# A change to a kernel

A Trainium2 kernel in Tile. Each change is traced through the code before it is run; then its result is given, and at the end why.

## The inputs

From the reference program:

~~~python
kernel_name = 'mk_adj_resnorm_d2_adj_64_d89787'
def setup_inputs(seed: int = 0):
    np.random.seed(seed)
    _w = jnp.asarray
    def _rec_inputs():
        import jax
        import jax.numpy as jnp
        _gk = jax.random.key(seed)
        x = -0.0002928 + 1 * jax.random.normal(jax.random.fold_in(_gk, 1), (8, 2048, 64), jnp.float32)
        _a = jax.random.bernoulli(jax.random.fold_in(_gk, 2), 0.00195312, (2048, 2048))
        _a = jnp.logical_or(_a, jnp.swapaxes(_a, -1, -2))
        _a = jnp.logical_or(_a, jnp.eye(2048, dtype=bool))
        _af = _a.astype(jnp.float32)
        _af = _af / jnp.maximum(_af.sum(-1, keepdims=True), 1.0)
        adj = _af
        return x, adj
    x, adj = _rec_inputs()
    def _L0_gnn_setup():
        import jax, jax.numpy as jnp
        import numpy as np
        key = jax.random.key(seed)
        ks = jax.random.split(key, 5)
        B, N, IN, OUT, K, D = (32, 2048, 64, 64, 3, 16)
        x = jax.random.normal(ks[0], (B, N, IN), dtype=jnp.float32)
        A = jax.random.uniform(ks[1], (N, N), dtype=jnp.float32)
        A = A / jnp.sum(A, axis=-1, keepdims=True)
        embedding = jax.random.normal(ks[2], (N, D), dtype=jnp.float32) * 0.3
        weight = jax.random.normal(ks[3], (D, K, IN, OUT), dtype=jnp.float32) * 0.1
        bias = jax.random.normal(ks[4], (D, OUT), dtype=jnp.float32) * 0.1
        return {'x': x, 'A': A, 'embedding': embedding, 'weight': weight, 'bias': bias}
    _L0_gnn_all = _L0_gnn_setup()
    _L0_gnn_in = {k: v for k, v in _L0_gnn_all.items() if k in ('embedding', 'weight', 'bias', )}
    del _L0_gnn_all
    def _L1_gnn_setup():
        import jax, jax.numpy as jnp
        import numpy as np
        B, N, IN_SIZE, K, OUT = (32, 2048, 64, 2, 64)
        NUM_MATRICES = 2 * K + 1
        key = jax.random.key(seed)
        k1, k2, k3, k4 = jax.random.split(key, 4)
        inputs_and_state = jax.random.normal(k1, (B, N, IN_SIZE), dtype=jnp.float32)
        support0 = jax.random.uniform(k2, (N, N), dtype=jnp.float32) / N
        support1 = jax.random.uniform(k3, (N, N), dtype=jnp.float32) / N
        fan_in, fan_out = (IN_SIZE * NUM_MATRICES, OUT)
        std = 1.414 * np.sqrt(2.0 / (fan_in + fan_out))
        weight = jax.random.normal(k4, (fan_in, fan_out), dtype=jnp.float32) * std
        bias = jnp.zeros((OUT,), dtype=jnp.float32)
        return {'inputs_and_state': inputs_and_state, 'support0': support0, 'support1': support1, 'weight': weight, 'bias': bias}
    _L1_gnn_all = _L1_gnn_setup()
    _L1_gnn_in = {k: v for k, v in _L1_gnn_all.items() if k in ('weight', 'bias', )}
    del _L1_gnn_all
    return {
        "x": x,
        "adj": adj,
        "L0_gnn_embedding": _L0_gnn_in["embedding"],
        "L0_gnn_weight": _L0_gnn_in["weight"],
        "L0_gnn_bias": _L0_gnn_in["bias"],
        "L1_gnn_weight": _L1_gnn_in["weight"],
        "L1_gnn_bias": _L1_gnn_in["bias"],
    }
~~~

## The kernel

This version passes the check below. Parts that the changes do not touch are left out, as marked.

~~~python
from contextlib import ExitStack
import concourse.bass as bass
import concourse.tile as tile
from concourse import mybir
from concourse.masks import make_identity
from concourse._compat import with_exitstack
F32 = mybir.dt.float32
F32R = mybir.dt.float32r
I32 = mybir.dt.int32
AF = mybir.ActivationFunctionType
ALU = mybir.AluOpType
AX = mybir.AxisListType
PSUM = bass.MemoryType.PSUM
P = 128
B, N, C = 8, 2048, 64
NT = N // P
D = 16
# ... lines 18 to 25 stand in the diff
    h, j = divmod(t, NT // 2)
    return adj[h, :, :, j * P : (j + 1) * P].rearrange("k m n -> m k n")
@with_exitstack
def pattern(
    ctx: ExitStack,
    tc: tile.TileContext,
    x: bass.AP,
    xT: bass.AP,
    adj: bass.AP,
    diag: bass.AP,
    rcols: bass.AP,
    bias: bass.AP,
    pack: bass.AP,
    w0: bass.AP,
    out: bass.AP,
    flag: bass.AP,
):
    nc = tc.nc
    def pool(stack, name, bufs, **kw):
        return stack.enter_context(tc.tile_pool(name=name, bufs=bufs, **kw))
    keep = pool(ctx, "fkeep", 1)
    work = pool(ctx, "fwork", 2)
# ... lines 48 to 56 stand in the diff
    work2 = pool(layer0, "fwork2", 2)
    def bank(name):
        return psum.tile([P, 2, 512], F32, tag="ps", name=name)
    z0 = [z0pool.tile([P, B * C], F32, tag=f"z0_{k}", name=f"z0_{k}") for k in range(NT)]
    z1 = keep.tile([P, NT, B * C], F32, tag="z1", name="z1")
    z2 = keep.tile([P, NT, B * C], F32, tag="z2", name="z2")
    z = [z0, [z1[:, t, :] for t in range(NT)], [z2[:, t, :] for t in range(NT)]]
    def bc(s, t):
# ... lines 65 to 75 stand in the diff
    ebias = const.tile([P, NT, C], F32, tag="ebias", name="ebias")
    w = [const.tile([P, D, C], F32, tag=f"w{k}", name=f"w{k}") for k in range(3)]
    v = const.tile([P, 3, C], F32, tag="v", name="v")
# ... lines 79 to 88 stand in the diff
        nc.vector.memset(idle, 0.0)
        for _ in range(WARM):
            nc.tensor.matmul(pb[0][:, 0, :], lhsT=idle[:, :P], rhs=idle[:, P:], start=True, stop=True)
        nc.vector.memset(eps, EPS)
        nc.vector.memset(part, 1.0 / C)
        make_identity(nc, ident)
        for j in range(4):
            for g in range(4):
                q = slice(32 * g, 32 * g + D)
                nc.tensor.matmul(
                    pb[g // 2][:, g % 2, j * C : (j + 1) * C], lhsT=eT[q, j * P : (j + 1) * P], rhs=b0_sb[q],
                    start=True, stop=True, tile_position=(32 * g, 0),
                )
        for h in range(2):
# ... lines 103 to 183 stand in the diff
                nc.tensor.transpose(pt[:, h, j * C : (j + 1) * C], src[q, 2 * j * C : 2 * (j + 1) * C], ident[q, q])
        tt = work2.tile([P, B // 2, P], F32, tag=tag, name=tag)
        nc.scalar.copy(
            tt.rearrange("p j (h n) -> p h j n", h=2), pt[:, :, : B // 2 * C].rearrange("p h (j n) -> p h j n", n=C)
        )
        return tt
    def wide(c):
# ... lines 191 to 197 stand in the diff
        nc.scalar.activation(sd, ss, AF.Sqrt, bias=eps, scale=1.0 / C)
        r0 = col("ln_r0")
        nc.vector.reciprocal(r0, sd)
        q = col("ln_q")
        nc.vector.scalar_tensor_tensor(q, r0, -0.5, r0, ALU.mult, ALU.mult)
        nc.vector.tensor_tensor(q, q, va, ALU.mult)
        r = col("ln_r")
        nc.vector.scalar_tensor_tensor(r, q, 1.5, r0, ALU.add, ALU.mult)
        return r
    def square_sums(src, to):
        sq = work.tile([P, B, C], F32, tag="ln_sq", name="sq")
        nc.scalar.activation(sq, src, AF.Square)
        nc.vector.tensor_reduce(to, sq, AX.X, ALU.add)
    def layernorm(src):
        s = work.tile([P, B], F32, tag="ln_s", name="s")
        nc.vector.tensor_reduce(s, src, AX.X, ALU.add)
        nc.vector.tensor_tensor(s, s, part, ALU.mult)
        xc = xcpool.tile([P, B, C], F32, tag="ln_xc", name="xc")
        nc.gpsimd.tensor_tensor(xc, src, wide(s), ALU.subtract)
        ss = work.tile([P, B], F32, tag="ln_ss", name="ss")
        square_sums(xc, ss)
        nc.gpsimd.tensor_tensor(xc, xc, wide(rsqrt(ss)), ALU.mult)
        return xc
    def store(t, r):
        got = xcpool.tile([P, B, C], F32, tag="ln_xc", name="got")
        nc.gpsimd.tensor_tensor(got, bc(2, t), wide(r), ALU.mult)
        nc.scalar.dma_start(out=out[t], in_=got)
    def mix0(t, tt, between):
        acc = work.tile([P, B, C], F32, tag="acc", name="acc")
        for g in range(2):
            part = acc[:, 4 * g : 4 * g + 4, :]
            nc.gpsimd.tensor_tensor(
                part.rearrange("p (j i) c -> p j i c", j=2),
                bc(0, t)[:, 4 * g : 4 * g + 4, :].rearrange("p (i j) c -> p j i c", j=2),
# ... lines 232 to 238 stand in the diff
                for i in range(2):
                    for k in range(3):
                        for j in range(2):
                            q = slice(j * C, (j + 1) * C)
                            nc.tensor.matmul(
                                pm[:, j, i], lhsT=tt[k][q, 2 * g + i, :], rhs=w[k][q, ds, :],
                                start=(k == 0), stop=(k == 2),
                            )
                for d in range(DG):
                    dd = dg * DG + d
                    nc.vector.scalar_tensor_tensor(
# ... lines 250 to 258 stand in the diff
                    nc.tensor.matmul(
                        pm[:, j, i * 3 * C : (i + 1) * 3 * C], lhsT=hT[q, 2 * g + i, :], rhs=v[q],
                        start=True, stop=True,
                    )
            got = pm[:, :, : 6 * C].rearrange("p j (i k c) -> p j i k c", i=2, k=3)
            bs = slice(4 * g, 4 * g + 4)
            for s in range(2):
                nc.scalar.copy(bc(s, t)[:, bs, :].rearrange("p (i j) c -> p j i c", j=2), got[:, :, :, 2 - s, :])
            nc.vector.tensor_tensor(
                bc(2, t)[:, bs, :].rearrange("p (i j) c -> p j i c", j=2), got[:, :, :, 0, :],
# ... lines 269 to 362 stand in the diff
            if t + 1 < NT:
                done["tt"] = operands(t + 1)
        new = t, mix0(t, tt, between)
        tt = done.get("tt")
# ... lines 367 to 375 stand in the diff
        return c
    def check():
        zeros = work.tile([P, NT], F32, tag="zeros", name="zeros")
        nc.vector.tensor_scalar(zeros, rcol, 0.0, None, ALU.is_equal)
        bad = work.tile([P, 1], F32, tag="bad", name="bad")
        nc.vector.tensor_tensor(bad, count("n_nz", nonzero), count("n_eq", equal), ALU.not_equal)
        nc.vector.tensor_add(bad, bad, count("n_0", zeros))
        ones = work.tile([P, 1], F32, tag="ones", name="ones")
        nc.vector.memset(ones, 1.0)
# ... lines 385 to 417 stand in the diff
            for i in range(8):
                k = 8 * c + i
                add_block([a], s[:, i, :], hls[k], k == 0, k == NT - 1)
# ... lines 421 to 427 stand in the diff
            if t == 11:
                late_values["scales"] = rsqrt(sums.rearrange("p t b -> p (t b)"))
# ... lines 430 to 442 stand in the diff
@with_exitstack
def general(
    ctx: ExitStack,
    tc: tile.TileContext,
    x: bass.AP,
    adj: bass.AP,
    bias: bass.AP,
    pack: bass.AP,
    w0: bass.AP,
    out: bass.AP,
):
    nc = tc.nc
    const = ctx.enter_context(tc.tile_pool(name="const", bufs=1))
    zpool = ctx.enter_context(tc.tile_pool(name="z", bufs=1))
    work = ctx.enter_context(tc.tile_pool(name="work", bufs=2))
    apool = ctx.enter_context(tc.tile_pool(name="adj", bufs=SLOTS))
    ps_hop = ctx.enter_context(tc.tile_pool(name="ps_hop", bufs=2, space=PSUM))
    ps_tp = ctx.enter_context(tc.tile_pool(name="ps_tp", bufs=2, space=PSUM))
    ps_mix = ctx.enter_context(tc.tile_pool(name="ps_mix", bufs=2, space=PSUM))
    z = [zpool.tile([P, 2, B, C], F32, tag=f"z{t}", name=f"z{t}") for t in range(NT)]
    ident = const.tile([P, P], F32, tag="ident", name="ident")
    make_identity(nc, ident)
    emb_sb = const.tile([P, NT, D], F32, tag="emb", name="emb_sb")
    ebias = const.tile([P, NT, C], F32, tag="ebias", name="ebias")
    w = [const.tile([P, D, C], F32, tag=f"w{k}", name=f"w{k}") for k in range(3)]
    v = const.tile([P, 3, C], F32, tag="v", name="v")
    bias1 = const.tile([P, C], F32, tag="bias1", name="bias1")
    def load_constants():
        nc.gpsimd.dma_start(out=emb_sb, in_=pack[:, : NT * D].rearrange("p (t d) -> p t d", d=D))
        b0_sb = work.tile([D, C], F32, tag="ln_xc", name="b0_sb")
        nc.gpsimd.dma_start(out=b0_sb, in_=bias[0:D, N // 4 :])
        for g in range(4):
            eT = work.tile([D, N // 4], F32, tag="acc", name=f"eT{g}")
            nc.gpsimd.dma_start(out=eT, in_=bias[32 * g : 32 * g + D, : N // 4])
# ... lines 477 to 482 left out
        wl = work.tile([P, 5, C], F32, tag="ln_sq", name="wl")
        nc.gpsimd.dma_start(
            out=wl, in_=pack[:, NT * D + C :].rearrange("p (k o) -> p k o", k=5)
        )
        w24 = work.tile([P, C], F32, tag="x2", name="w24")
        nc.vector.tensor_add(w24, wl[:, 2, :], wl[:, 4, :])
        nc.vector.tensor_sub(v[:, 0, :], wl[:, 0, :], w24)
        for h in range(2):
            q = slice(h * C, (h + 1) * C)
            nc.vector.tensor_add(v[q, 0, :], v[q, 0, :], ident[q, q])
        nc.vector.tensor_add(v[:, 1, :], wl[:, 1, :], wl[:, 3, :])
        nc.vector.tensor_scalar_mul(v[:, 2, :], w24, 2.0)
        nc.gpsimd.dma_start(out=bias1, in_=pack[:, NT * D : NT * D + C])
    blocks = {}
    def load_block(t, tag):
        a = apool.tile([P, NT, P], F32, tag="a", name=f"a{t}_{tag}")
        nc.sync.dma_start(out=a, in_=rows(adj, t))
# ... lines 500 to 505 left out
    def hop(t, src, ks):
        ph = ps_hop.tile([P, B, C], F32, tag="hop", name="ph")
        for j, k in enumerate(ks):
            nc.tensor.matmul(ph, lhsT=blocks[t][:, k, :], rhs=src(k), start=(j == 0), stop=(j == NT - 1))
        return ph
    def first_sums(slabs):
        accs = [ps_hop.tile([P, B, C], F32, tag="hop", name="ph") for _ in range(2)]
        accs += [ps_tp.tile([P, B, C], F32, tag="tp", name="pt") for _ in range(2)]
        for _ in range(2):
            pm = ps_mix.tile([P, 2, B, C], F32, tag="mix", name="pm")
            accs += [pm[:, 0], pm[:, 1]]
        for k in range(NT):
            for t in range(FIRST):
                nc.tensor.matmul(
                    accs[t], lhsT=slabs[k][:, t, :], rhs=z[k][:, 0], start=(k == 0), stop=(k == NT - 1)
                )
        for t in range(FIRST):
            nc.scalar.copy(z[t][:, 1], accs[t])
    def transpose(src, tag):
        tt = work.tile([P, B // 2, P], F32, tag=tag, name=tag)
        pt = ps_tp.tile([P, B // 2, P], F32, tag="tp", name="pt")
        for j in range(B // 2):
            nc.tensor.transpose(pt[:, j, :], src[:, 2 * j : 2 * j + 2, :], ident)
        nc.scalar.copy(tt, pt)
        return tt
    def layernorm(src):
        def col(name):
            return work.tile([P, B], F32, tag=name, name=name)
        def wide(c):
            return c.unsqueeze(2).to_broadcast([P, B, C])
        s = col("ln_s")
        nc.vector.tensor_reduce(s, src, AX.X, ALU.add)
        nm = col("ln_nm")
        nc.vector.tensor_scalar_mul(nm, s, -1.0 / C)
        xc = work.tile([P, B, C], F32, tag="ln_xc", name="xc")
        nc.gpsimd.tensor_tensor(xc, src, wide(nm), ALU.add)
        sq = work.tile([P, B, C], F32, tag="ln_sq", name="sq")
        nc.scalar.activation(sq, xc, AF.Square)
        ss = col("ln_ss")
        nc.vector.tensor_reduce(ss, sq, AX.X, ALU.add)
        va = col("ln_v")
        nc.vector.tensor_scalar(va, ss, 1.0 / C, EPS, ALU.mult, ALU.add)
# ... lines 548 to 554 left out
        nc.vector.tensor_scalar(q, q, -0.5, 1.5, ALU.mult, ALU.add)
        r = col("ln_r")
        nc.vector.tensor_mul(r, r0, q)
        nc.gpsimd.tensor_tensor(xc, xc, wide(r), ALU.mult)
        return xc
    def mix0(t, tt):
        acc = work.tile([P, B, C], F32, tag="acc", name="acc")
        for g in range(2):
            part = acc[:, 4 * g : 4 * g + 4, :]
            nc.gpsimd.tensor_tensor(
                part.rearrange("p (j i) c -> p j i c", j=2),
                z[t][:, 0, 4 * g : 4 * g + 4, :].rearrange("p (i j) c -> p j i c", j=2),
                ebias[:, t : t + 1, :].unsqueeze(1).to_broadcast([P, 2, 2, C]), ALU.add,
            )
            for dg in range(D // DG):
                ds = slice(dg * DG, (dg + 1) * DG)
                pm = ps_mix.tile([P, 2, 2, DG, C], F32, tag="mix", name="pm")
                for i in range(2):
                    for k in range(3):
                        for j in range(2):
                            q = slice(j * C, (j + 1) * C)
                            nc.tensor.matmul(
                                pm[:, j, i], lhsT=tt[k][q, 2 * g + i, :], rhs=w[k][q, ds, :],
                                start=(k == 0), stop=(k == 2),
                            )
                for d in range(DG):
# ... lines 581 to 585 left out
    def project(t, h, u):
        hT = transpose(h, "hT")
        for g in range(2):
            pm = ps_mix.tile([P, 2, 512], F32, tag="mix", name="pu")
            for i in range(2):
                for j in range(2):
                    q = slice(j * C, (j + 1) * C)
                    nc.tensor.matmul(
                        pm[:, j, i * 3 * C : (i + 1) * 3 * C], lhsT=hT[q, 2 * g + i, :], rhs=v[q],
                        start=True, stop=True,
                    )
            got = pm[:, :, : 6 * C].rearrange("p j (i k c) -> p j i k c", i=2, k=3)
            bs = slice(4 * g, 4 * g + 4)
            for k in range(2):
                nc.scalar.copy(u[t][:, k, bs, :].rearrange("p (i j) c -> p j i c", j=2), got[:, :, :, 2 - k, :])
            nc.vector.tensor_tensor(
                z[t][:, 0, bs, :].rearrange("p (i j) c -> p j i c", j=2), got[:, :, :, 0, :],
                bias1.unsqueeze(1).unsqueeze(1).to_broadcast([P, 2, 2, C]), ALU.add,
            )
    ks = list(range(NT))
    with tc.tile_pool(name="slab", bufs=1) as spool:
        slabs = []
        for k in range(NT):
            nc.scalar.dma_start(out=z[k][:, 0], in_=x[k])
            slabs.append(spool.tile([P, FIRST, P], F32, tag=f"s{k}", name=f"s{k}"))
# ... lines 611 to 623 left out
    ks = order
    order = next_order(order)
    behind = mixed = None
    for i, t in enumerate(order):
# ... lines 628 to 636 left out
        if behind is not None:
            mixed = bt, mix0(bt, tt)
# ... lines 639 to 643 left out
    ks = order
# ... lines 645 to 649 left out
    ks = order
    order = next_order(order)
    for i, t in enumerate(order):
        ph = hop(t, lambda k: z[k][:, 1], ks)
        acc = work.tile([P, B, C], F32, tag="acc", name="acc")
# ... lines 655 to 657 left out
def gnn_kernel(tc, x, xT, adj, diag, rcols, bias, pack, w0, out):
    nc = tc.nc
    with tc.tile_pool(name="flag", bufs=1) as fpool:
        flag = fpool.tile([1, 1], I32, tag="flag", name="flag")
        odd = pattern(tc, x, xT, adj, diag, rcols, bias, pack, w0, out, flag)
        with tc.If(odd > 0):
            general(tc, x, adj, bias, pack, w0, out)
def kernel(x, adj, L0_gnn_embedding, L0_gnn_weight, L0_gnn_bias, L1_gnn_weight, L1_gnn_bias):
# ... lines 666 to 670 left out
    def spread(a):
        to = _np.zeros((4, 32, a.shape[2]), a.dtype)
# ... lines 673 to 676 left out
    x, adj, emb = _np.asarray(x), _np.asarray(adj), _np.asarray(L0_gnn_embedding)
# ... lines 678 to 697 left out
    args = [nc.dram_tensor(k, a.shape, mybir.dt.from_np(a.dtype), kind="ExternalInput").ap() for k, a in arrays.items()]
    args.append(nc.dram_tensor("out_0", (NT, P, B, C), F32, kind="ExternalOutput").ap())
# ... lines 700 to 702 left out
    got = r.results[0]["out_0"]
    got = got.reshape(NT, P, 2, 2, 2, C).transpose(2, 4, 3, 0, 1, 5)
    return lay(got.reshape(B, N, C))
~~~

## The check

Each version is built for the chip and then run in the instruction-level simulator with its race detector on. The run must end, and the outputs must be finite and agree with the reference within bounds. A version can fail by a data race, a semaphore race, a deadlock, NaN or inf, wrong values, a read of memory that it has not written, or a refusal by the build. The simulator fills memory that was never written with NaN and refuses most reads of bytes that still belong to an earlier tile. Tile gives a tile its slot at its first write; tiles of one tag take their slots in the order in which the code first writes them, while other ready work may be reordered; a deadlock over slots is found when the kernel is built.

## Change 1, to the kernel above

~~~diff
--- before.py
+++ after.py
@@ -18,8 +18,8 @@
 DG = 4
 EPS = 1e-5
 FIRST = 8
-HL = 3
-RAW = 6
+HL = 8
+RAW = 5
 WARM = 7
 SLOTS = 3
 def rows(adj, t):
@@ -48,9 +48,11 @@
     xcpool = pool(ctx, "fxc", 4)
     rawp = pool(ctx, "fraw", RAW)
     spool = pool(ctx, "fs", 4)
+    rowpool = pool(ctx, "frow", 1, side="right")
+    scratch = pool(ctx, "fdram", 1, space=bass.MemoryType.DRAM)
     psum = pool(ctx, "fps", 4, space=PSUM)
     hops = ctx.enter_context(ExitStack())
-    hpool = pool(hops, "fhl", HL, side="right")
+    hpool = pool(ctx, "fhl", HL, side="right")
     z0pool = pool(hops, "fz0", 1, side="right")
     layer0 = ctx.enter_context(ExitStack())
     const = pool(layer0, "fconst", 1)
@@ -65,11 +67,11 @@
         return z[s][t].rearrange("p (b c) -> p b c", c=C)
     rcol = keep.tile([P, NT], F32, tag="rcol", name="rcol")
     equal = keep.tile([P, 2 * NT], F32, tag="equal", name="equal")
-    nonzero = keep.tile([P, 3 * NT], F32, tag="nonzero", name="nonzero")
+    nonzero = keep.tile([P, 2 * NT], F32, tag="nonzero", name="nonzero")
     eps = keep.tile([P, 1], F32, tag="eps", name="eps")
     part = keep.tile([P, B], F32, tag="part", name="part")
-    rrow = const.tile([P, N], F32, tag="rrow", name="rrow")
-    ident = const.tile([P, P], F32, tag="ident", name="ident")
+    rrow = rowpool.tile([P, N], F32, tag="rrow", name="rrow")
+    ident = keep.tile([P, P], F32, tag="ident", name="ident")
     pack_sb = const.tile([P, NT * D + C], F32, tag="pack", name="pack_sb")
     emb_sb = pack_sb[:, : NT * D].rearrange("p (t d) -> p t d", d=D)
     bias1 = pack_sb[:, NT * D :]
@@ -79,10 +81,15 @@
     def load(q, to, src):
         return tc.keep_in_program_order(q.dma_start(out=to, in_=src))
     late_copies = []
+    in_order = []
+    def ordered(ins):
+        if in_order:
+            tc.keep_in_program_order(ins)
     def first_constants():
         load(nc.scalar, z[0][0], x[0].rearrange("n b c -> n (b c)"))
         bias_sb = rawp.tile([P, N // 4 + C], F32, tag="raw", name="bias_sb")
         load(nc.scalar, bias_sb, bias)
+        load(nc.scalar, rcol, rcols)
         eT, b0_sb = bias_sb[:, : N // 4], bias_sb[:, N // 4 :]
         pb = [bank("pb") for _ in range(2)]
         idle = spool.tile([P, 5 * P], mybir.dt.bfloat16, tag="s", name="idle")
@@ -103,81 +110,81 @@
             to = ebias[:, 8 * h : 8 * h + 8, :].rearrange("p (g t) c -> p g (t c)", g=2)
             late_copies.append((to, pb[h][:, :, : 4 * C]))
     wl = work2.tile([P, 5, C], F32, tag="t0", name="wl")
-    loads = [(rcol, rcols), (pack_sb, pack[:, : NT * D + C])]
-    loads += [(wl.rearrange("p k o -> p (k o)"), pack[:, NT * D + C :]), (rrow, diag.to_broadcast([P, N]))]
+    loads = [(pack_sb, pack[:, : NT * D + C]), (wl.rearrange("p k o -> p (k o)"), pack[:, NT * D + C :])]
     loads += [(w[k].rearrange("p d o -> p (d o)"), w0[k]) for k in range(3)]
+    loads += [(rrow, diag.to_broadcast([P, N]))]
     def work_out_weights():
-        nc.vector.tensor_sub(w[0], w[0], w[2])
-        nc.vector.tensor_scalar_mul(w[2], w[2], 2.0)
+        ordered(nc.vector.tensor_sub(w[0], w[0], w[2]))
+        ordered(nc.vector.tensor_scalar_mul(w[2], w[2], 2.0))
         w24 = work2.tile([P, C], F32, tag="w24", name="w24")
-        nc.vector.tensor_add(w24, wl[:, 2, :], wl[:, 4, :])
-        nc.vector.tensor_sub(v[:, 0, :], wl[:, 0, :], w24)
+        ordered(nc.vector.tensor_add(w24, wl[:, 2, :], wl[:, 4, :]))
+        ordered(nc.vector.tensor_sub(v[:, 0, :], wl[:, 0, :], w24))
         for h in range(2):
             q = slice(h * C, (h + 1) * C)
-            nc.vector.tensor_add(v[q, 0, :], v[q, 0, :], ident[q, q])
-        nc.vector.tensor_add(v[:, 1, :], wl[:, 1, :], wl[:, 3, :])
-        nc.vector.tensor_scalar_mul(v[:, 2, :], w24, 2.0)
+            ordered(nc.vector.tensor_add(v[q, 0, :], v[q, 0, :], ident[q, q]))
+        ordered(nc.vector.tensor_add(v[:, 1, :], wl[:, 1, :], wl[:, 3, :]))
+        ordered(nc.vector.tensor_scalar_mul(v[:, 2, :], w24, 2.0))
         mean = work2.tile([P, 4], F32, tag="mean", name="mean")
-        nc.vector.tensor_reduce(mean[:, :3], v, AX.X, ALU.add)
-        nc.vector.tensor_reduce(mean[:, 3:], bias1, AX.X, ALU.add)
-        nc.vector.tensor_scalar_mul(mean, mean, 1.0 / C)
-        nc.vector.tensor_tensor(v, v, mean[:, :3].unsqueeze(2).to_broadcast([P, 3, C]), ALU.subtract)
-        nc.vector.tensor_tensor(bias1, bias1, mean[:, 3:].to_broadcast([P, C]), ALU.subtract)
-    in_order = []
-    def vector(ins):
-        if in_order:
-            tc.keep_in_program_order(ins)
-    def load_slab(k, n0, width):
-        raw = rawp.tile([P, width], F32, tag="raw", name="raw")
+        ordered(nc.vector.tensor_reduce(mean[:, :3], v, AX.X, ALU.add))
+        ordered(nc.vector.tensor_reduce(mean[:, 3:], bias1, AX.X, ALU.add))
+        ordered(nc.vector.tensor_scalar_mul(mean, mean, 1.0 / C))
+        ordered(nc.vector.tensor_tensor(v, v, mean[:, :3].unsqueeze(2).to_broadcast([P, 3, C]), ALU.subtract))
+        ordered(nc.vector.tensor_tensor(bias1, bias1, mean[:, 3:].to_broadcast([P, C]), ALU.subtract))
+    def load_slab(src, shape):
+        raw = rawp.tile(shape, F32, tag="raw", name="raw")
+        load(nc.sync, raw, src)
+        return raw
+    def slab(k, n0, width):
         h, j = divmod(n0, N // 2)
-        tc.keep_in_program_order(nc.sync.dma_start(out=raw, in_=adj[h, k, :, j : j + width]))
-        return raw
+        return load_slab(adj[h, k, :, j : j + width], [P, width])
     def places(raw):
         s = spool.tile(list(raw.shape), F32R, tag="s", name="s")
-        vector(nc.vector.tensor_scalar(s, raw, 0.0, None, ALU.not_equal))
+        ordered(nc.vector.tensor_scalar(s, raw, 0.0, None, ALU.not_equal))
         return s
-    def places_equal(raw, n0, count):
-        s = spool.tile(list(raw.shape), F32R, tag="s", name="s")
-        nc.vector.scalar_tensor_tensor(
-            s, raw, 0.0, rrow[:, n0 : n0 + raw.shape[1]], ALU.add, ALU.is_equal, accum_out=count
+    def test(k, h):
+        raw = slab(k, h * HALF, HALF)
+        r, count = rrow[:, h * HALF : (h + 1) * HALF], equal[:, h * NT + k : h * NT + k + 1]
+        return lambda: ordered(
+            nc.vector.scalar_tensor_tensor(raw, raw, 0.0, r, ALU.add, ALU.is_equal, accum_out=count)
         )
-        return s
-    def places_counted(raw, count):
-        s = spool.tile(list(raw.shape), F32R, tag="s", name="s")
-        nc.vector.tensor_scalar(s, raw, 0.0, 0.0, ALU.not_equal, ALU.add, accum_out=count)
-        return s
-    def halves(src, pool=hpool, tag="hl"):
-        hl = pool.tile([P, 2, B * C], F32R, tag=tag, name="hl")
-        nc.scalar.copy(hl[:, 0], src)
-        vector(nc.vector.tensor_tensor(hl[:, 1], src, hl[:, 0], ALU.subtract))
-        return hl
+    def halves(src, to):
+        ordered(nc.scalar.copy(to[0], src))
+        ordered(nc.vector.tensor_tensor(to[1], src, to[0], ALU.subtract))
+        return to
     def add_block(accs, s, hl, first, last):
         for i, a in enumerate(accs):
             for h in range(2):
                 nc.tensor.matmul(
-                    a, lhsT=s[:, i * P : (i + 1) * P], rhs=hl[:, h],
+                    a, lhsT=s[:, i * P : (i + 1) * P], rhs=hl[h],
                     start=(first and h == 0), stop=(last and h == 1),
                 )
-    def run(steps, ahead=2):
-        got = {}
-        for i in range(-ahead, len(steps)):
-            if i + ahead < len(steps):
-                got[i + ahead] = steps[i + ahead][0]()
+    todo = []
+    def run(steps, ahead=2, far=4):
+        features, got = {}, {}
+        for i in range(-far, len(steps)):
+            if i + far < len(steps):
+                features[i + far] = steps[i + far][0]()
+            if 0 <= i + ahead < len(steps):
+                got[i + ahead] = steps[i + ahead][1]()
             if i >= 0:
-                steps[i][1](*got.pop(i))
+                steps[i][2](got.pop(i), features.pop(i))
+                for _ in range(2):
+                    if todo:
+                        todo.pop(0)()
                 yield
     def banks(n):
         pairs = [bank("acc") for _ in range(n // 2)]
         return [p[:, i] for p in pairs for i in range(2)]
-    def evict(s, t, a, on_act):
+    def evict(to, t, a, on_act):
+        r = rcol[:, t : t + 1]
         if on_act:
-            got = work.tile([P, B * C], F32, tag="acc", name="got")
-            nc.scalar.activation(got, a, AF.Copy, scale=rcol[:, t : t + 1])
-            nc.gpsimd.tensor_tensor(z[s][t], z[s][t], got, ALU.add)
+            got = work.tile(list(a.shape), F32, tag="acc", name="got")
+            ordered(nc.scalar.activation(got, a, AF.Copy, scale=r))
+            ordered(nc.gpsimd.tensor_tensor(to, to, got, ALU.add))
         else:
-            nc.vector.scalar_tensor_tensor(z[s][t], a, rcol[:, t : t + 1], z[s][t], ALU.mult, ALU.add)
-    def transpose(src, tag):
-        pt = bank("pt")
+            ordered(nc.vector.scalar_tensor_tensor(to, a, r, to, ALU.mult, ALU.add))
+    def transpose(src, tag, pt=None):
+        pt = bank("pt") if pt is None else pt
         for j in range(B // 2):
             for h in range(2):
                 q = slice(h * C, (h + 1) * C)
@@ -191,7 +198,7 @@
         return c.unsqueeze(2).to_broadcast([P, B, C])
     def rsqrt(ss):
         def col(name):
-            return work.tile(list(ss.shape), F32, tag=f"{name}{ss.shape[1]}", name=name)
+            return (work if ss.shape[1] == B else keep).tile(list(ss.shape), F32, tag=f"{name}{ss.shape[1]}", name=name)
         va = col("ln_v")
         nc.vector.scalar_tensor_tensor(va, ss, 1.0 / C, eps.to_broadcast(list(ss.shape)), ALU.mult, ALU.add)
         sd = col("ln_sd")
@@ -232,7 +239,7 @@
                 ebias[:, t : t + 1, :].unsqueeze(1).to_broadcast([P, 2, 2, C]), ALU.add,
             )
             for dg in range(D // DG):
-                if g == 1 and dg == 2:
+                if g == 1 and dg == D // DG - 1:
                     between()
                 ds = slice(dg * DG, (dg + 1) * DG)
                 pm = bank("pm").rearrange("p j (i d c) -> p j i d c", i=2, d=DG)
@@ -250,9 +257,9 @@
                         part, pm[:, :, :, d, :].rearrange("p j i c -> p (j i) c"), emb_sb[:, t, dd : dd + 1], part, ALU.mult, ALU.add
                     )
         return layernorm(acc)
-    def project(t, hT):
+    def project(t, hT, pus=None):
         for g in range(2):
-            pm = bank("pu")
+            pm = bank("pu") if pus is None else pus[g]
             for i in range(2):
                 for j in range(2):
                     q = slice(j * C, (j + 1) * C)
@@ -269,94 +276,198 @@
                 bias1.unsqueeze(1).unsqueeze(1).to_broadcast([P, 2, 2, C]), ALU.add,
             )
     HALF = N // 2
+    Q = N // 4
+    BC = B * C // 2
+    KK = NT // 2
     first_constants()
-    def hop_x(g, k):
+    sums_of = scratch.tile([KK, 2, P, 4, Q], F32, tag="sums", name="sums_of")
+    S1, S2, S4, S3 = range(4)
+    couple = []
+    def put_together(g, kk):
+        x0, x1 = couple
+        couple.clear()
+        to = z2[:, 4 * (kk % 4) : 4 * (kk % 4) + 4, :]
+        for i, (a, b, op) in enumerate((
+            (x0[:, 1], x1[:, 1], ALU.add), (to[:, S1], x0[:, 0], ALU.subtract),
+            (x1[:, 0], to[:, S2], ALU.subtract), (x0[:, 0], x0[:, 1], ALU.subtract),
+        )):
+            ordered(nc.vector.tensor_tensor(to[:, i], a, b, op))
+        ordered(nc.gpsimd.dma_start(out=sums_of[kk, g], in_=to))
+    def hop_x(g, kk, j):
+        k = kk + KK * j
+        def features():
+            if g == 0 and k > 0:
+                load(nc.sync, z[0][k], x[k].rearrange("n b c -> n (b c)"))
         def operands():
+            hl = [hpool.tile([P, B * C], F32R, tag="hl", name="hl") for _ in range(2)]
             if g == 0 and k == 0:
-                raws = [load_slab(0, j * HALF // 2, HALF // 2) for j in range(2)]
-                hl = halves(z[0][0])
-                in_order.append(True)
-                ss = [places(raw) for raw in raws]
+                s = spool.tile([P, 2, Q], F32R, tag="s", name="s")
+                raws = [load_slab(adj[h, 0, :, :Q], [P, Q]) for h in range(2)]
+                halves(z[0][0], hl)
+                for h in range(2):
+                    ordered(nc.vector.tensor_scalar(s[:, h], raws[h], 0.0, None, ALU.not_equal))
                 for to, src in late_copies:
-                    vector(nc.vector.tensor_copy(to, src))
-                in_order.clear()
-                return ss, hl
-            if g == 0:
-                load(nc.sync, z[0][k], x[k].rearrange("n b c -> n (b c)"))
-            raw = load_slab(k, g * HALF, HALF)
-            if (g or k >= 8) and loads:
-                load(nc.sync, *loads.pop(0))
-            return [places(raw)], halves(z[0][k])
-        def use(ss, hl):
-            if k == 0:
+                    ordered(nc.vector.tensor_copy(to, src))
+                return s, hl
+            raw = load_slab(adj[:, k, :, g * Q : (g + 1) * Q].rearrange("h m n -> m h n"), [P, 2, Q])
+            return places(raw), halves(z[0][k], hl)
+        def use(got, _):
+            s, hl = got
+            if kk == 0 and j == 0:
                 accs[:] = banks(8)
-            n = 8 // len(ss)
-            for j, s in enumerate(ss):
-                add_block(accs[n * j : n * (j + 1)], s, hl, k == 0, k == NT - 1)
-            if k == NT - 1:
+            last = kk == KK - 1 and j == 1
+            add_block(accs, s.rearrange("p h n -> p (h n)"), hl, kk == 0 and j == 0, last)
+            if last:
                 for i, a in enumerate(accs):
-                    t = 8 * g + i
+                    t = 4 * g + i if i < 4 else 4 * g + i + 4
                     if i % 2:
-                        nc.vector.tensor_scalar_mul(z[1][t], a, rcol[:, t : t + 1])
+                        ordered(nc.vector.tensor_scalar_mul(z[1][t], a, rcol[:, t : t + 1]))
                     else:
-                        nc.scalar.activation(z[1][t], a, AF.Copy, scale=rcol[:, t : t + 1])
-                if g == 1:
+                        ordered(nc.scalar.activation(z[1][t], a, AF.Copy, scale=rcol[:, t : t + 1]))
+            seen = work.tile([P, 2, Q], mybir.dt.bfloat16, tag="ln_sq", name="seen")
+            i = g * NT + k
+            ordered(nc.scalar.activation(seen, s, AF.Copy, accum_out=nonzero[:, i : i + 1]))
+            couple.append(s)
+            if j == 1:
+                put_together(g, kk)
+        return features, operands, use
+    M1, M6, M7, M5, M3, M2, M4 = PRODUCTS = (
+        ((0, 0), "B11", None), (S2, "T2", None), (S3, "T3", None), (S1, "T1", (1, 1)),
+        (S4, "B22", (0, 1)), ((0, 1), "B21", (0, 0)), ((1, 1), "T4", (1, 0)),
+    )
+    def seven_products(s, to, done, first=None):
+        sums, kept = [], {}
+        def sum_of_y(kk, name):
+            def quarter(half, b):
+                return z[s][kk + KK * (half - 1)][:, (b - 1) * BC : b * BC]
+            def add(to, a, b, op):
+                ordered(nc.vector.tensor_tensor(to, a, b, op))
+                return to
+            if name[0] == "B":
+                return quarter(int(name[1]), int(name[2]))
+            if name == "T2":
+                if kk % 2 == 0:
+                    tag = "acc" if kk < KK // 2 else "ln_sq"
+                    kept[kk // 2] = work.tile([P, 2, BC], F32, tag=tag, name="t2")
+                y = kept[kk // 2][:, kk % 2]
+                return add(y, add(y, quarter(2, 2), quarter(1, 2), ALU.subtract), quarter(1, 1), ALU.add)
+            y = xcpool.tile([P, BC], F32, tag="ln_xc", name="y")
+            if name == "T4":
+                return add(y, kept[kk // 2][:, kk % 2], quarter(2, 1), ALU.subtract)
+            a, b = (quarter(1, 2), quarter(1, 1)) if name == "T1" else (quarter(2, 2), quarter(1, 2))
+            return add(y, a, b, ALU.subtract)
+        def step(p, kk):
+            which, name, finished = PRODUCTS[p]
+            def features():
+                if first is not None and (p, kk) == (1, 2):
+                    first(*sums[1])
+                hl = hpool.tile([P, 2, BC], F32R, tag="hl", name="hl")
+                return halves(sum_of_y(kk, name), [hl[:, 0], hl[:, 1]])
+            def operands():
+                if isinstance(which, tuple):
+                    S = places(slab(kk + KK * which[1], which[0] * HALF, HALF))
+                else:
+                    S = spool.tile([P, 2, Q], F32, tag="s", name="s")
+                    load(nc.sync, S, sums_of[kk, :, :, which, :].rearrange("g m n -> m g n"))
+                    S = S.rearrange("p g n -> p (g n)").bitcast(F32R)
+                if s == 1 and loads:
+                    load(nc.sync, *loads.pop(0))
+                return S
+            def use(S, hl):
+                if p == 0 and kk == 0:
+                    sums.extend([bank("accT") for _ in range(2)] for _ in range(2))
+                acc = sums[p % 2]
+                for i in range(2):
+                    for h in range(2):
+                        for c in range(2):
+                            nc.tensor.matmul(
+                                acc[i][:, c], lhsT=hl[h][:, i * P : (i + 1) * P], rhs=S[:, c * 512 : (c + 1) * 512],
+                                start=(kk == 0 and h == 0), stop=(kk == KK - 1 and h == 1),
+                            )
+                if kk < KK - 1:
+                    return
+                for i in range(2):
+                    for c in range(2):
+                        todo.append(lambda i=i, c=c: put(acc[i][:, c], i, c))
+                while p == 6 and todo:
+                    todo.pop(0)()
+                if finished is not None:
+                    todo.extend([lambda: None, lambda: None])
+                    done(*finished, acc)
+                if s == 1 and p == 4:
                     work_out_weights()
-        return operands, use
-    def hop_z1(g, k):
-        def operands():
-            i = g * NT + k
-            return places_equal(load_slab(k, g * HALF, HALF), g * HALF, equal[:, i : i + 1]), halves(z[1][k])
-        def use(s, hl):
-            if k == 0:
-                accs[:] = [bank("accT") for _ in range(B // 2)]
-            for i in range(B // 2):
-                for h in range(2):
-                    for c in range(2):
-                        nc.tensor.matmul(
-                            accs[i][:, c], lhsT=hl[:, h, i * P : (i + 1) * P], rhs=s[:, c * 512 : (c + 1) * 512],
-                            start=(k == 0 and h == 0), stop=(k == NT - 1 and h == 1),
-                        )
-            if k == NT - 1:
-                for i in range(B // 2):
-                    for c in range(2):
-                        n0, t0 = g * HALF + c * 512, 8 * g + 4 * c
-                        to = z2[:, t0 : t0 + 4, i * P : (i + 1) * P]
-                        r = rrow[:, n0 : n0 + 512].rearrange("p (t n) -> p t n", n=P)
-                        got = accs[i][:, c].rearrange("p (t n) -> p t n", n=P)
-                        if c == 0:
-                            nc.vector.tensor_tensor(to, got, r, ALU.mult)
-                        else:
-                            nc.scalar.copy(to, got)
-                            nc.gpsimd.tensor_tensor(to, to, r, ALU.mult)
-        return operands, use
+            def put(src, i, c):
+                src = src.rearrange("p (t n) -> p t n", n=P)
+                def add(where, first, op=ALU.add):
+                    ordered(nc.vector.tensor_tensor(to(*where, i, c), to(*first, i, c), src, op))
+                product = PRODUCTS[p]
+                if product is M1:
+                    ordered(nc.scalar.copy(to(0, 0, i, c), src))
+                elif product is M6:
+                    add((0, 1), (0, 0))
+                elif product is M7:
+                    add((1, 0), (0, 1))
+                elif product is M5:
+                    add((1, 1), (1, 0))
+                    add((0, 1), (0, 1))
+                else:
+                    add(finished, finished, ALU.subtract if product is M4 else ALU.add)
+            return features, operands, use
+        return [step(p, kk) for p in range(7) for kk in range(KK)]
+    def to_z2(a, b, i, c):
+        return z2[:, 8 * a + 4 * c : 8 * a + 4 * c + 4, (2 * b + i) * P : (2 * b + i + 1) * P]
+    def times_r(a, b, i, c):
+        n0 = a * HALF + c * 512
+        r = rrow[:, n0 : n0 + 512].rearrange("p (t n) -> p t n", n=P)
+        ordered(nc.gpsimd.tensor_tensor(to_z2(a, b, i, c), to_z2(a, b, i, c), r, ALU.mult))
+    def done_z2(a, b, acc):
+        for c in range(2):
+            for i in range(2):
+                todo.append(lambda i=i, c=c: times_r(a, b, i, c))
     accs = []
-    for _ in run([hop(g, k) for hop in (hop_x, hop_z1) for g in range(2) for k in range(NT)]):
+    in_order.append(True)
+    steps = [hop_x(g, kk, j) for g in range(2) for kk in range(KK) for j in range(2)]
+    for _ in run(steps + seven_products(1, to_z2, done_z2)):
         pass
+    while todo:
+        todo.pop(0)()
+    in_order.clear()
+    for _ in range(2):
+        bank("skip")
     def operands(t):
         xt = work2.tile([P, B // 2, P], F32, tag="t0", name="xt")
         nc.gpsimd.dma_start(out=xt, in_=xT[t])
         return [xt, transpose(z[1][t], "t1"), z[2][t].rearrange("p (j n) -> p j n", n=P)]
-    def hop_h(g, first, n, k):
-        def operands():
-            if g == 0 and k == NT - 1:
-                project(mixed[0], transpose(mixed[1].rearrange("p b c -> p (b c)"), "hT"))
-                layer0.close()
-            i = g * NT + k
-            return places_counted(load_slab(k, first * P, n * P), nonzero[:, i : i + 1]), halves(z[0][k])
-        def use(s, hl):
-            if k == 0:
-                accs[:] = banks(n)
-            add_block(accs, s, hl, k == 0, k == NT - 1)
-            if k == NT - 1:
-                for i, a in enumerate(accs):
-                    evict(1, first + i, a, i % 2)
-        return operands, use
-    third = run([hop_h(g, first, n, k) for g, (first, n) in enumerate(((0, 4), (8, 8), (4, 4))) for k in range(NT)])
+    zT, tpool = {}, ExitStack()
+    def first_of_h(x0, x1):
+        project(mixed[0], transpose(mixed[1].rearrange("p b c -> p (b c)"), "hT", x0), (x1, x0))
+        layer0.close()
+        in_order.append(True)
+        t_pool = pool(tpool, "fzT", 1, reuse_waits="tile")
+        for a in range(2):
+            for c in range(2):
+                zT[a, c] = t_pool.tile([P, 4, B * C], F32, tag=f"zT{a}{c}", name="zT")
+    def to_zT(a, b, i, c):
+        return zT[a, c][:, :, (2 * b + i) * P : (2 * b + i + 1) * P]
+    def done_zT(a, b, acc):
+        def back(i, c):
+            bank = acc[i][:, c].rearrange("p (u n) -> p u n", u=2)
+            for u in range(2):
+                t = 4 * i + 2 * c + u
+                for j in range(2):
+                    src = zT[a, t // 4][:, t % 4, (2 * b + j) * P : (2 * b + j + 1) * P]
+                    nc.tensor.transpose(bank[:, u, j * P : (j + 1) * P], src, ident)
+            for u in range(2):
+                t = 8 * a + 4 * i + 2 * c + u
+                evict(z[1][t][:, b * BC : (b + 1) * BC], t, bank[:, u], c)
+        for i in range(2):
+            for c in range(2):
+                todo.append(lambda i=i, c=c: back(i, c))
     mixed = None
     tt = operands(0)
     for t in range(NT):
         done = {}
+        test(t // 2, t % 2)()
         def between():
             if mixed is not None:
                 done["hT"] = transpose(mixed[1].rearrange("p b c -> p (b c)"), "hT")
@@ -367,9 +478,6 @@
         if mixed is not None:
             project(mixed[0], done["hT"])
         mixed = new
-    for _ in third:
-        pass
-    hops.close()
     def count(name, src):
         c = work.tile([P, 1], F32, tag=name, name=name)
         nc.vector.tensor_reduce(c, src, AX.X, ALU.add)
@@ -385,33 +493,68 @@
         pf = bank("pf")
         nc.tensor.matmul(pf[0:1, 0, 0:1], lhsT=bad, rhs=ones, start=True, stop=True)
         nc.vector.tensor_scalar(flag, pf[0:1, 0, 0:1], 0.0, None, ALU.is_gt)
+    def load_flag():
         loaded, (odd,) = nc.values_load_multi_w_load_instructions(flag[0:1, 0:1], min_val=0, max_val=1)
         for load in loaded:
             behind.enter_context(tc.issue_after(load.ins))
         return odd
-    late = pool(ctx, "flate", 1, reuse_waits="tile")
-    ks = [0, 1, 2, 3, 8, 9, 10, 11, 12, 13, 14, 15, 4, 5, 6, 7]
+    EARLY = 8
+    late = []
+    ks = list(range(NT))
     hls = {}
     sums = keep.tile([P, 8, B], F32, tag="sums", name="sums")
     late_values = {}
     def hop_g(k):
+        tests = []
+        def features():
+            if k == 0:
+                hops.close()
+            if k == EARLY:
+                tpool.close()
+            if k in (0, EARLY):
+                side = dict(side="right") if k == 0 else {}
+                late.append(pool(ctx, f"flate{k}", 1, reuse_waits="tile", **side))
+            hl = late[-1].tile([P, 2, B * C], F32R, tag=f"hl{k}", name="hl")
+            hls[k] = halves(z[1][k], [hl[:, 0], hl[:, 1]])
+            return hls[k]
         def operands():
-            hls[k] = halves(z[1][k], late, f"hl{k}")
-            return places(load_slab(k, 0, HALF)), hls[k]
+            s = places(slab(k, 0, HALF))
+            if k > 0:
+                tests.append(test(KK + (k - 1) // 2, (k - 1) % 2))
+            if k == NT - 1:
+                tests.append(test(NT - 1, 1))
+            return s
         def use(s, hl):
-            if k == ks[0]:
-                accs[:] = banks(8)
-            add_block(accs, s, hl, k == ks[0], k == ks[-1])
-            if k == ks[-1]:
+            if k == 0:
+                bank("skip"), bank("skip")
+                accs[:] = banks(4)
+                add_block(accs, s, hl, True, False)
+                waiting.append((s[:, 4 * P :], hl, True, False))
+                return
+            add_block(accs[:4], s, hl, False, k == NT - 1)
+            if k == 1:
+                while todo:
+                    todo.pop(0)()
+                accs.extend(banks(4))
+                add_block(accs[4:], *waiting.pop())
+            add_block(accs[4:], s[:, 4 * P :], hl, False, k == NT - 1)
+            todo.extend(tests)
+            if k == NT - 1:
                 for t, a in enumerate(accs):
-                    evict(2, t, a, t % 2)
-        return operands, use
+                    evict(z[2][t], t, a, t % 2)
+                while todo:
+                    todo.pop(0)()
+        return features, operands, use
+    waiting = []
     def hop_tile(t, c):
         def operands():
+            in_order.clear()
             raw = rawp.tile([P, 8, P], F32, tag="raw", name="raw")
             tc.keep_in_program_order(nc.sync.dma_start(out=raw, in_=rows(adj, t)[:, 8 * c : 8 * c + 8, :]))
-            return (places(raw),)
-        def use(s):
+            return places(raw)
+        def features():
+            pass
+        def use(s, _):
             if c == 0:
                 late_values["acc"] = bank("a")[:, 0]
             a = late_values["acc"]
@@ -421,7 +564,9 @@
             if c == 0:
                 return
             if t == 9:
-                late_values["odd"] = check()
+                check()
+            if t == 10:
+                late_values["odd"] = load_flag()
             for o in (2 * t - 16, 2 * t - 15):
                 if o < 8:
                     square_sums(bc(2, o), sums[:, o, :])
@@ -430,13 +575,14 @@
             if t >= 12:
                 for o in (2 * t - 24, 2 * t - 23):
                     store(o, late_values["scales"][:, o * B : (o + 1) * B])
-            evict(2, t, a, False)
+            evict(z[2][t], t, a, False)
             ss = work.tile([P, B], F32, tag="ln_ss", name="ss")
             square_sums(bc(2, t), ss)
             store(t, rsqrt(ss))
-        return operands, use
+        return features, operands, use
     behind = ExitStack()
-    for _ in run([hop_g(k) for k in ks] + [hop_tile(t, c) for t in range(8, NT) for c in range(2)]):
+    third = seven_products(0, to_zT, done_zT, first_of_h)
+    for _ in run(third + [hop_g(k) for k in ks] + [hop_tile(t, c) for t in range(8, NT) for c in range(2)]):
         pass
     behind.close()
     return late_values["odd"]
~~~

### Trace

1. The main hunks:
   - HL goes from 3 to 8 and RAW from 6 to 5.
   - New pools `frow` (SBUF, right side) and `fdram` (DRAM). `fhl` moves from `hops` to `ctx`.
   - `nonzero` shrinks to 2*NT columns. `rrow` and `ident` leave `const`.
   - `ordered` replaces `vector`, and it wraps ScalarE, VectorE and GpSimd work.
   - `rcol` is loaded early, and the list `loads` is reordered.
   - `run` gains a third stage (`far=4`) and the queue `todo`, two pops a step.
   - `evict` takes a destination. `transpose` and `project` take optional banks.
   - `hop_x` walks couples (kk, kk+8), counts nonzeros, and writes sums of blocks through z2 to DRAM.
   - `seven_products` replaces `hop_z1` and `hop_h`, keeping T2 in `work` slots.
   - `test` fills `equal`. `hop_g` keeps halves in two late pools. `hop_tile` gets the new signature.

2. `hop_x` columns. `s` is [P, 2, 512], flattened. For i < 4 the columns are g*512 + i*128, so t = 4g+i. For i ≥ 4 they are 1024 + g*512 + (i-4)*128, so t = 4g+i+4. The eviction uses exactly these numbers: g=0 gives 0..3 and 8..11, g=1 gives 4..7 and 12..15. All sixteen z1 tiles are written once.

3. Does the product phase read z1 before it is written? Its first steps have index 32 and up, and features run 4 ahead. Iterations 28 to 31 therefore emit kk = 0..3 of M1, which read z1[0..3], written at step 15. kk = 4 is emitted at iteration 32, after the evictions of step 31. Closed by the g=0 set containing 0..3.

4. Slots of "hl" (8) at that seam. The order is op30 (2 tiles), use28, f33, op31 (2 tiles), use29. At op31 the live tiles are 29, 29, 30, 30, 31, 31 and f32, f33, which is 8. The next one, f34, comes after use29 frees two. It fits.

5. Slots of "s" (4). `couple` holds x0 until the odd step. The tile of step i+2 can take the slot of step i-2. For even i, tile i-2 was last read in `put_together` at use(i-1), already emitted. For odd i its reads were at use(i-2). No cycle here.

6. Slots of "raw" (5). At the start: `bias_sb`, two half slabs, and the slabs of steps 1 and 2, making 5. In `hop_g` the tests of k, k+1 and k+2 can be outstanding with one slab that `places` consumes at once. At k=1 `todo` is drained before tests are added, so no backlog grows. Fits.

7. Who writes `nonzero` and `equal`? `i = g * NT + k` covers 0..31. `test(t // 2, t % 2)` covers k = 0..7 in the mixing loop, and `hop_g` covers n = 0..14 plus `test(NT - 1, 1)` for k = 8..15. Both arrays are complete before `check()` at t == 9.

8. Sums through DRAM: `sums_of[kk, g]` is written by `nc.gpsimd.dma_start` and later loaded by `load(nc.sync, S, ...)`. It is a pool tile, so the dependency is tracked from writer to reader; the z2 staging rows are likewise tracked. The values are small integers, so viewing them as F32R loses nothing.

9. PSUM in the third hop. `first` runs at features (1, 2), index 10, emitted at iteration 6. `sums` exists from use(0, 0), and `sums[1]` is first accumulated into at iteration 8. The transpose and projection use its two tiles before that. `project` writes z0[15], which T2 reads only at kk = 7, emitted later. Closed.

10. Now the life of the T2 tiles. The lines are
   `tag = "acc" if kk < KK // 2 else "ln_sq"` and `kept[kk // 2] = work.tile([P, 2, BC], F32, tag=tag, name="t2")`.
   KK is 8, so kk = 0 and kk = 2 each take an "acc" slot, and kk = 4 and 6 each take an "ln_sq" slot. `work = pool(ctx, "fwork", 2)` gives two slots a tag. Both "acc" slots are held from p = 1. The last readers are `add(y, kept[kk // 2][:, kk % 2], quarter(2, 1), ALU.subtract)` for T4, at p = 6: kk = 0, 1 for kept[0] and kk = 2, 3 for kept[1].

11. Does anything else want "acc" or "ln_sq" between p = 1 and p = 6? For s == 1: `done_z2` calls `times_r`, which allocates nothing, and `put` writes z2 directly. `seen` in ln_sq belongs to steps before 32. So the second hop is free of it.

12. For s == 0 `done_zT` queues `back(i, c)`, which calls `evict(z[1][t]..., t, bank[:, u], c)`. With c = 1, `on_act` is true and `got = work.tile(list(a.shape), F32, tag="acc", name="got")` asks for an "acc" slot. When? `finished` is set first for M5, p = 3. At its last kk, `todo` receives four puts, two empty lambdas and four backs in the order (0,0), (0,1), (1,0), (1,1). Two go right after that use, then two a step: p = 4, kk = 0 takes puts, kk = 1 the empties, kk = 2 takes back(0,0) and back(0,1). The latter allocates `got` at p = 4, when kept[0] and kept[1] occupy both slots and p = 6 features are far off (emitted from p = 5, kk = 4).

13. Could the scheduler hoist the T4 reads and free a slot? `first_of_h` does `in_order.append(True)`, so `ordered` pins these instructions. `got` is written by `ordered(nc.scalar.activation(got, ...))`. Every later `halves` has `ordered(nc.scalar.copy(to[0], src))` behind it on ScalarE, then `ordered(nc.vector.tensor_tensor(to[1], src, to[0], ...))` on VectorE. The T4 subtraction is a VectorE instruction in program order after the `halves` subtractions of late p = 4 and p = 5. Thus: activation waits for kept[0]'s release; the release waits for T4 on VectorE; T4 waits for an earlier VectorE subtraction; that one needs a ScalarE copy queued behind the activation. The circle is closed and does not depend on timing. The Trainium skill states that the ScalarE and VectorE queues are strict FIFO, so neither gets past its head at run time.

14. Is a slot possibly free after all, by shape? A tag shares its slots whatever the shape, so the [P, 256] `got` has no slot of its own. `mix0`'s last `acc` was released earlier and does not add one. The first `back` with c = 1 therefore finds none.

15. Weighing. Indices, raw, s and hl slots, PSUM reuse and test coverage close. The circle on "acc" is certain, since two slots are held over p = 1..6 while `got` is needed at p = 4. A space refusal cannot be totalled, since some tiles are unseen; the F32R bitcast is a lesser doubt. The forecast is that scheduling over slots stalls while the kernel is built.

Verdict before the run: it deadlocks (chance of passing: 6 in 100).

### Result

The version deadlocked.

~~~text
DeadlockException: Deadlock detected!
Tile got_5867 (needed by I-5868, InstActivation from kernel.py::182) is waiting for a slot of tag 'acc' of pool 'fwork' (bufs=2); all of that tag's slots are held by t2_5346, t2_5414.
Tile raw_6026 (needed by I-6027, InstDMACopy from kernel.py::82) is waiting for a slot of tag 'raw' (without tag= or offset=, a tile's tag is its name) of pool 'fraw' (bufs=5); all of that tag's slots are held by raw_5931, raw_5946, raw_5963, raw_5980, raw_5995.
If the tiles on a line above must be live at the same time, raise bufs= for their tag or give some of them another tag.
  line 846, in kernel: with tile.TileContext(nc) as tc:
~~~

## Trying a fix

Steps 10 to 13 found it: got_5867 is the `got` of `back` with c = 1, and t2_5346 and t2_5414 are kept[0] and kept[1] in both "acc" slots. The five held raw slabs are a consequence, since their `places` stand later on the blocked VectorE.

~~~diff
--- before.py
+++ after.py
@@ -460,5 +460,5 @@
             for u in range(2):
                 t = 8 * a + 4 * i + 2 * c + u
-                evict(z[1][t][:, b * BC : (b + 1) * BC], t, bank[:, u], c)
+                evict(z[1][t][:, b * BC : (b + 1) * BC], t, bank[:, u], False)
         for i in range(2):
             for c in range(2):
~~~

With False, `evict` adds straight from PSUM into z1 on VectorE, as c = 0 already does, so no "acc" slot is asked for before T4 has read T2. No space is added. The evictions of `hop_g` still take "acc", but after the last T4 read. The raw slabs should then drain in order. What remains is a second fault in the late pools, PSUM rotation or F32R view that the deadlock hid. Chance of passing: 77 in 100.

The patched version passed the check.

The run confirms the cause: without the request for an "acc" slot in `back`, the build orders, the raw line goes with `RAW` still 5, and the outputs agree in the simulator; the patched version was not run on a chip. It cures the fault, but gives up the share that ScalarE and GpSimd had of these evictions. `hop_g` keeps its "acc" request, safely after the T4 reads.

## Why change 1 failed

The deciding rule, from the code and the message: tiles of one tag share its `bufs` slots, whatever their shape, and a slot comes free only after its tile's last use. The first kernel also put `got` in "acc", but beside tiles such as `acc` that were soon released; no T2 tile held that tag across several products.

On a chip. The build stops while the instructions are being ordered, so no program exists and nothing reaches a chip.

The trace in hindsight. Steps 10, 12 and 13 decided it, and recounted they hold, as does the four-step lead by which the first T4 features are emitted at p = 5, kk = 4. Step 8 rests on Tile tracking a DRAM pool tile. The space total in step 15 was left open for unprinted tiles; the patched version adds no tile and was built, so it fits. The lesser doubt over the F32R bitcast is settled for the simulator: the patched version keeps that line.

To carry over. When a change keeps a tile alive across many steps under an existing tag, list every other allocation of that tag before its last use, including work deferred through a queue, and compare with `bufs`. Then see whether pinned program order or a data dependence stops the last use from running first.
